# A change to a kernel

A Trainium2 kernel in raw Bass. Each change is traced through the code before it is run; then its result is given, and at the end why.

## The inputs

The reference program's inputs, by name, type and shape:

~~~text
x: float32 [128, 32, 256]
ctx_1024: float32 [128, 257, 256]
L0_xattn_Wq: float32 [256, 256]
L0_xattn_bq: float32 [256]
L0_xattn_Wk: float32 [256, 256]
L0_xattn_bk: float32 [256]
L0_xattn_Wv: float32 [256, 256]
L0_xattn_bv: float32 [256]
L0_xattn_Wo: float32 [256, 256]
L0_xattn_bo: float32 [256]
L0_attn_w_Q: float32 [256, 256]
L0_attn_w_K: float32 [256, 256]
L0_attn_w_V: float32 [256, 256]
L0_ffn_router_w: float32 [8, 256]
L0_ffn_w_gate: float32 [8, 512, 256]
L0_ffn_w_up: float32 [8, 512, 256]
L0_ffn_w_down: float32 [8, 256, 512]
L1_xattn_Wq: float32 [256, 256]
L1_xattn_Wo: float32 [256, 256]
L1_attn_W_qkv: float32 [256, 3072]
L1_attn_W_out: float32 [1024, 256]
L1_ffn_weight: float32 [256, 256]
~~~

## The kernel

This version passes the check below. Parts that the changes do not touch are left out, as marked.

~~~python
from contextlib import ExitStack
import numpy as np
import concourse.bass as bass
from concourse import mybir
F32 = mybir.dt.float32
F32R = mybir.dt.float32r
BF16 = mybir.dt.bfloat16
U32 = mybir.dt.uint32
ALU = mybir.AluOpType
ACT = mybir.ActivationFunctionType
AX_X = mybir.AxisListType.X
P = 128
B, T, D = 128, 32, 256
S = 257
S_EVEN = S + 1
KD = D // P
H = 16
BPG = P // T
G = B * T // P
GPS = 4
SG = G // GPS
BPS = BPG * GPS
HPH = H // KD
XD = D // H
HG = 4
HPG = H // HG
CHUNKS = [(0, 86), (86, 86), (172, 85)]
E, HID = 8, 512
KH = HID // P
D1 = 64
F1 = H * D1
LN_EPS = 1e-5
NEG_INF = -1e9
ROUND = 1.5 * 2.0 ** 23
class Program:
    def __init__(self, nc, stack):
        self.nc, self.stack = nc, stack
        self.sems, self.count, self.done = {}, {}, {}
        self.queues = {e: [] for e in ("tensor", "vector", "scalar", "gpsimd", "sync")}
        self.reached = {e: {} for e in self.queues}
    def do(self, engine, emit, done=None, inc=1):
        sem = None
        if done is not None:
            kind = done[0]
            if kind not in self.sems:
                self.sems[kind] = self.stack.enter_context(self.nc.semaphore(kind))
                self.count[kind] = 0
            self.count[kind] += inc
            assert done not in self.done, done
            self.done[done] = (kind, self.count[kind])
            sem = self.sems[kind]
        self.queues[engine].append((emit, sem, inc))
    def wait(self, engine, *names):
        self.queues[engine].append((None, names, 0))
# ... lines 55 to 71 left out
            def _(eng):
                self._emit("sync", eng)
            @block.gpsimd
            def _(eng):
                self._emit("gpsimd", eng)
            @block.scalar
            def _(eng):
                self._emit("scalar", eng)
            @block.vector
            def _(eng):
                self._emit("vector", eng)
            @block.tensor
            def _(eng):
                self._emit("tensor", eng)
    def dma(self, out, in_, done):
        self.do("sync", lambda e: e.dma_start(out, in_), done, 16)
    def matmul(self, out, lhsT, rhs, start=True, stop=True, done=None):
        self.do("tensor", lambda e: e.matmul(out, lhsT, rhs, start=start, stop=stop), done)
    def transpose(self, out, in_, ident, done=None):
        self.do("tensor", lambda e: e.transpose(out, in_, ident), done)
    def activation(self, out, in_, func, done=None, **kw):
        self.do("scalar", lambda e: e.activation(out, in_, func, **kw), done)
    def tensor_tensor(self, out, in0, in1, op, done=None, engine="vector"):
        self.do(engine, lambda e: e.tensor_tensor(out, in0, in1, op), done)
    def tensor_scalar(self, out, in0, s1, s2, op0, op1=None, done=None):
        if op1 is None:
            self.do("vector", lambda e: e.tensor_scalar(out, in0, s1, s2, op0), done)
        else:
            self.do("vector", lambda e: e.tensor_scalar(out, in0, s1, s2, op0, op1), done)
    def scalar_tensor_tensor(self, out, in0, scalar, in1, op0, op1, done=None):
        self.do("vector", lambda e: e.scalar_tensor_tensor(out=out, in0=in0, scalar=scalar, in1=in1,
                                                           op0=op0, op1=op1), done)
    def reduce(self, out, in_, op, done=None, **kw):
        self.do("vector", lambda e: e.tensor_reduce(out, in_, AX_X, op, **kw), done)
    def reciprocal(self, out, in_, done=None):
        self.do("vector", lambda e: e.reciprocal(out, in_), done)
    def copy(self, out, in_, done=None, engine="vector"):
        self.do(engine, lambda e: e.tensor_copy(out, in_), done)
    def memset(self, out, value, done=None, engine="vector"):
        self.do(engine, lambda e: e.memset(out, value), done)
    def split_product(self, out, lhs, rhs, pieces, done=None):
        steps = []
        for k in range(pieces):
            (lh, ll), (rh, rl) = lhs(k), rhs(k)
            steps += [(lh, rh), (lh, rl), (ll, rh)]
        for n, (a, b) in enumerate(steps):
            last = n == len(steps) - 1
            self.matmul(out, a, b, start=n == 0, stop=last, done=done if last else None)
class Split:
    def __init__(self, nc, stack, name, shape):
        self.hi = stack.enter_context(nc.sbuf_tensor(name + "_hi", shape, F32R))
        self.lo = stack.enter_context(nc.sbuf_tensor(name + "_lo", shape, F32R))
    def fill(self, p, src, at, name, ready, free=(), bias=None, lo_engine="vector"):
        hi, lo = at(self.hi), at(self.lo)
        p.wait("scalar", *ready, *free)
        if bias is None:
            p.activation(hi, src, ACT.Copy, done=("hi_" + name[0], *name[1:]))
        else:
            p.activation(hi, src, ACT.Identity, bias=bias, done=("hi_" + name[0], *name[1:]))
        p.wait(lo_engine, *ready, *free, ("hi_" + name[0], *name[1:]))
        if bias is None:
            p.tensor_tensor(lo, src, hi.bitcast(F32), ALU.subtract, ("lo_" + name[0], *name[1:]), lo_engine)
        else:
            p.scalar_tensor_tensor(lo, src, bias, hi.bitcast(F32), ALU.add, ALU.subtract,
                                   done=("lo_" + name[0], *name[1:]))
    def pair(self, at):
        return at(self.hi), at(self.lo)
def both(kind, *rest):
    return ("hi_" + kind, *rest), ("lo_" + kind, *rest)
class Banks:
    def __init__(self, tiles):
        self.tiles, self.readers, self.n = tiles, [()] * len(tiles), 0
    def take(self, readers):
        slot = self.n % len(self.tiles)
        self.n += 1
        free, self.readers[slot] = self.readers[slot], readers
        return self.tiles[slot], free
class Weights:
    def __init__(self, p, nc, stack, tag, columns):
        self.p, self.nc, self.stack, self.tag = p, nc, stack, tag
        self.stage = stack.enter_context(nc.sbuf_tensor(f"stage_{tag}", [P, columns], F32))
        self.before = ()
    def load(self, name, dram):
        shape = list(dram.shape)
        n = int(np.prod(shape[1:]))
        w = Split(self.nc, self.stack, f"w_{name}_{self.tag}", [P, n])
        self.p.wait("sync", *self.before)
        self.p.dma(self.stage[:, 0:n], dram.rearrange("p a b -> p (a b)"), ("w_in", self.tag, name))
        w.fill(self.p, self.stage[:, 0:n], lambda t: t[:, :], ("w", self.tag, name),
               [("w_in", self.tag, name)])
        self.before = both("w", self.tag, name)
        w.ready = self.before
        w.width = shape[2]
        return w
def part(w, k, c0, c1):
    return w.pair(lambda t: t[:, k * w.width + c0:k * w.width + c1])
class LayerNorm:
    def __init__(self, p, nc, stack, tag, X, consts, dest):
        self.p, self.tag, self.X, self.consts, self.dest = p, tag, X, consts, dest
        t = lambda n, s: stack.enter_context(nc.sbuf_tensor(f"ln_{n}_{tag}", s, F32))
        self.stats = t("stats", [P, GPS, 6])
        self.mv = t("mean_var", [P, GPS, 2])
        self.var = t("var", [P, GPS])
        self.rstd = t("rstd", [P, GPS])
        self.xn = t("xn", [P, GPS, D])
    def normalise(self, s, ready):
# ... lines 178 to 185 left out
        p.tensor_scalar(self.var[:, :], self.mv[:, :, 1], LN_EPS, None, ALU.add, done=("ln_var", tag, s))
        p.wait("gpsimd", ("ln_var", tag, s))
        p.tensor_tensor(self.rstd[:, :], self.var[:, :], self.consts["minus_half"][:, :], ALU.pow,
                        done=("ln_rstd", tag, s), engine="gpsimd")
# ... lines 190 to 192 left out
        for j in range(GPS):
            p.tensor_scalar(self.xn[:, j, :], self.X[:, GPS * s + j, :], self.mv[:, j, 0:1],
                            self.rstd[:, j:j + 1], ALU.subtract, ALU.mult, done=("ln_xn", tag, s, j))
    def turn(self, s, banks, free):
        p, tag = self.p, self.tag
        for k in range(KD):
            bank, bank_free = banks.take(both("xT", tag, s, k))
            p.wait("tensor", ("ln_xn", tag, s, GPS - 1), *bank_free)
            for j in range(GPS):
                p.transpose(bank[:, j * P:(j + 1) * P], self.xn[:, j, k * P:(k + 1) * P],
                            self.consts["ident"][:, :], ("ln_T", tag, s, k) if j == GPS - 1 else None)
            self.dest.fill(p, bank[:, :], lambda t, k=k: self.at(t, s, k), ("xT", tag, s, k),
                           [("ln_T", tag, s, k)], free)
    def at(self, t, s, k):
        return t[:, k, :] if t.shape[2] == GPS * P else t[:, k, s * GPS * P:(s + 1) * GPS * P]
def cross_attention(p, nc, tag, X, ctx, consts, mats, biases, x_ready):
    with ExitStack() as stack:
        def sb(name, shape, dt=F32):
            return stack.enter_context(nc.sbuf_tensor(f"{name}_{tag}", shape, dt))
        def split(name, shape):
            return Split(nc, stack, f"{name}_{tag}", shape)
        loader = Weights(p, nc, stack, tag, KD * D)
# ... lines 215 to 217 left out
        all_weights = [r for m in w.values() for r in m.ready]
        xT = split("xT", [P, KD, GPS * P])
        ln = LayerNorm(p, nc, stack, tag, X, consts, xT)
        q32 = sb("q32", [P, GPS * P])
        qT = [split(f"qT{i}", [P, KD, GPS * P]) for i in range(2)]
        q_diag = [split(f"q_diag{i}", [P, KD, HPH * T]) for i in range(2)]
        ctx_in = [sb(f"ctx_in{i}", [P, KD, BPG, S]) for i in range(2)]
        ctxT = [split(f"ctxT{i}", [P, KD, S_EVEN]) for i in range(3)]
        kT = [split(f"kT{i}", [P, KD, S_EVEN]) for i in range(2)]
        v = [split(f"v{i}", [P, len(CHUNKS), D]) for i in range(3)]
        neg_max = [sb(f"neg_max{i}", [P, HG]) for i in range(2)]
        sums = [sb(f"sums{i}", [P, HG]) for i in range(2)]
        inv = [sb(f"inv{i}", [P, HG]) for i in range(2)]
        prob = [sb(f"prob{i}", [P, HG, S]) for i in range(2)]
        probT = [split(f"probT{i}", [P, len(CHUNKS), HG * P]) for i in range(3)]
        masked = sb("masked", [P, KD, HPH, T])
        attn32 = [sb(f"attn32{i}", [P, KD, P]) for i in range(2)]
        attnT = split("attnT", [P, KD, P])
        ps_score = stack.enter_context(nc.psum_tensor(f"ps_score_{tag}", [P, HG, 512], F32))
        probT_banks = Banks([stack.enter_context(nc.psum_tensor(f"ps_pT{i}_{tag}", [P, 512], F32))
                             for i in range(2)])
        banks = Banks([stack.enter_context(nc.psum_tensor(f"ps_{i}_{tag}", [P, 512], F32)) for i in range(2)])
        for i in range(3):
            for t in (ctxT[i].hi, ctxT[i].lo):
                p.memset(t[:, :, S:S_EVEN].bitcast(F32), 0.0, ("pad", tag, i, t.name))
        pads = [("pad", tag, i, t.name) for i in range(3) for t in (ctxT[i].hi, ctxT[i].lo)]
        bias_ready = []
        if biases:
            bq4 = sb("bq4", [P, KD])
            p.wait("vector", ("const_in",))
            p.tensor_scalar(bq4[:, :], biases["q"][:, :], XD ** -0.5, None, ALU.mult, done=("bq4", tag))
            bias_ready = [("bq4", tag)]
        def load_ctx(g):
            if g >= 2:
                p.wait("sync", *both("ctx", tag, (g - 1) * BPG - 1))
            p.dma(ctx_in[g % 2][:, :, :, :], ctx[g], (f"ctx_in{g % 2}", tag, g))
        def split_ctx(b):
            g, j = b // BPG, b % BPG
            free = [("k_ps", tag, b - 3, 1), ("v_ps", tag, b - 3, 1)] if b >= 3 else []
            ctxT[b % 3].fill(p, ctx_in[g % 2][:, :, j, :], lambda t: t[:, :, 0:S], ("ctx", tag, b),
                             [(f"ctx_in{g % 2}", tag, g)], free, lo_engine="gpsimd")
        def project_k(b, m):
            bank, free = banks.take(both("k", tag, b, m))
            p.wait("tensor", *both("ctx", tag, b), *free, *all_weights, *pads)
            p.split_product(bank[:, 0:S_EVEN], lambda k: part(w["k"], k, m * P, (m + 1) * P),
                            lambda k: ctxT[b % 3].pair(lambda t: t[:, k, :]), KD, ("k_ps", tag, b, m))
            old = [("score", tag, b - 2, HG - 1)] if b >= 2 else []
            kT[b % 2].fill(p, bank[:, 0:S_EVEN], lambda t: t[:, m, :], ("k", tag, b, m),
                           [("k_ps", tag, b, m)], old, biases["k"][:, m:m + 1] if biases else None)
        def project_v(b, n):
            cs = ([0, 1], [2])[n]
            bank, free = banks.take(both("v", tag, b, n))
            p.wait("tensor", *both("ctx", tag, b), *free)
            for c in cs:
                c0, sz = CHUNKS[c]
                p.split_product(bank[0:sz, (c - cs[0]) * D:(c - cs[0] + 1) * D],
                                lambda k: ctxT[b % 3].pair(lambda t: t[:, k, c0:c0 + sz]),
                                lambda k: part(w["v"], k, 0, D), KD,
                                ("v_ps", tag, b, n) if c == cs[-1] else None)
            old = [("pv", tag, b - 3)] if b >= 3 else []
            sz = CHUNKS[cs[0]][1]
            v[b % 3].fill(p, bank[0:sz, 0:len(cs) * D].rearrange("p (c d) -> p c d", d=D),
                          lambda t: t[0:sz, cs[0]:cs[-1] + 1, :], ("v", tag, b, n),
                          [("v_ps", tag, b, n)], old)
        def project_q(s):
            for m in range(KD):
                bank, free = banks.take((("q32", tag, s, m),))
                p.wait("tensor", *[r for k in range(KD) for r in both("xT", tag, s, k)], *free, *all_weights)
                p.split_product(bank[:, :], lambda k: part(w["q"], k, m * P, (m + 1) * P),
                                lambda k: xT.pair(lambda t: t[:, k, :]), KD, ("q_ps", tag, s, m))
                p.wait("vector", ("q_ps", tag, s, m), *bias_ready)
                if (s, m) != (0, 0):
                    p.wait("vector", *both("q", tag, *((s, 0) if m else (s - 1, 1))))
                p.tensor_scalar(q32[:, :], bank[:, :], XD ** -0.5, bq4[:, m:m + 1] if biases else 0.0,
                                ALU.mult, ALU.add, done=("q32", tag, s, m))
                old = [("q_diag_lo", tag, (s - 1) * BPS - 1)] if s >= 2 else []
                qT[s % 2].fill(p, q32[:, :], lambda t: t[:, m, :], ("q", tag, s, m), [("q32", tag, s, m)], old)
        def spread_q(b):
            s, j = b // BPS, b % BPS
            p.wait("gpsimd", *[r for m in range(KD) for r in both("q", tag, s, m)], ("const_in",))
            if b >= 2:
                p.wait("gpsimd", ("score", tag, b - 2, HG - 1))
            shape = [P, KD, HPH, T]
            mask = consts["head_rows"][:, :].unsqueeze(1).unsqueeze(3).to_broadcast(shape)
            for name, src, dst in (("q_diag_hi", qT[s % 2].hi, q_diag[b % 2].hi),
                                   ("q_diag_lo", qT[s % 2].lo, q_diag[b % 2].lo)):
                src = src[:, :, j * T:(j + 1) * T].bitcast(F32).unsqueeze(2).to_broadcast(shape)
                p.tensor_tensor(dst[:, :, :].rearrange("p m (h q) -> p m h q", q=T), src, mask, ALU.mult,
                                done=(name, tag, b), engine="gpsimd")
        def scores(b):
            for hg in range(HG):
                m, c0 = hg // 2, hg % 2 * P
                p.wait("tensor", ("q_diag_lo", tag, b), *both("k", tag, b, m))
                if b:
                    p.wait("tensor", ("exp", tag, b - 1, hg))
                p.split_product(ps_score[:, hg, 0:S_EVEN], lambda k: q_diag[b % 2].pair(lambda t: t[:, m, c0:c0 + P]),
                                lambda k: kT[b % 2].pair(lambda t: t[:, m, :]), 1, ("score", tag, b, hg))
        def find_max(b, n):
            p.wait("vector", ("score", tag, b, 2 * n + 1))
            if b >= 2:
                p.wait("vector", ("exp", tag, b - 2, HG - 1))
            p.reduce(neg_max[b % 2][:, 2 * n:2 * n + 2], ps_score[:, 2 * n:2 * n + 2, 0:S], ALU.max,
                     ("neg_max", tag, b, n), negate=True)
        def exponentials(b, n):
            if b >= 2:
                p.wait("scalar", ("prob_T", tag, b - 2, 2), ("inv", tag, b - 2))
            p.wait("scalar", ("neg_max", tag, b, n))
            for hg in (2 * n, 2 * n + 1):
                p.activation(prob[b % 2][:, hg, :], ps_score[:, hg, 0:S], ACT.Exp, ("exp", tag, b, hg),
                             bias=neg_max[b % 2][:, hg:hg + 1], accum_out=sums[b % 2][:, hg:hg + 1])
        def normalise(b):
            p.wait("vector", ("exp", tag, b, HG - 1))
            if b >= 2:
                p.wait("vector", ("prob", tag, b - 2, HG - 1))
            p.reciprocal(inv[b % 2][:, :], sums[b % 2][:, :], ("inv", tag, b))
            p.wait("vector", ("inv", tag, b))
            for hg in range(HG):
                t = prob[b % 2][:, hg, :]
                p.tensor_scalar(t, t, inv[b % 2][:, hg:hg + 1], None, ALU.mult, done=("prob", tag, b, hg))
        def turn_prob(b, c):
            bank, free = probT_banks.take(both("pT", tag, b, c))
            c0, sz = CHUNKS[c]
            p.wait("tensor", ("prob", tag, b, HG - 1), *free)
            for hg in range(HG):
                p.transpose(bank[0:sz, hg * P:(hg + 1) * P], prob[b % 2][:, hg, c0:c0 + sz],
                            consts["ident"][:, :], ("prob_T", tag, b, c) if hg == HG - 1 else None)
            old = [("pv", tag, b - 3)] if b >= 3 else []
            probT[b % 3].fill(p, bank[0:sz, :], lambda t: t[0:sz, c, :], ("pT", tag, b, c),
                              [("prob_T", tag, b, c)], old)
        def weigh_v(b):
            g, j = b // BPG, b % BPG
            bank, free = banks.take((("masked", tag, b),))
            p.wait("tensor", *free, *[r for c in range(3) for r in both("pT", tag, b, c)],
                   *[r for n in range(2) for r in both("v", tag, b, n)])
            for m in range(KD):
                cols = lambda t, c: t[0:CHUNKS[c][1], c, m * P:(m + 1) * P]
                rows = lambda t, c: t[0:CHUNKS[c][1], c, m * HPH * T:(m + 1) * HPH * T]
                p.split_product(bank[:, m * HPH * T:(m + 1) * HPH * T], lambda c: v[b % 3].pair(lambda t: cols(t, c)),
                                lambda c: probT[b % 3].pair(lambda t: rows(t, c)), len(CHUNKS),
                                ("pv", tag, b) if m == KD - 1 else None)
            shape = [P, KD, HPH, T]
            p.wait("vector", ("pv", tag, b), ("const_in",))
            if b:
                p.wait("vector", ("attn32", tag, b - 1))
            p.tensor_tensor(masked[:, :, :, :], bank[:, :].rearrange("p (m h q) -> p m h q", m=KD, q=T),
                            consts["head_rows"][:, :].unsqueeze(1).unsqueeze(3).to_broadcast(shape), ALU.mult,
                            done=("masked", tag, b))
            p.wait("vector", ("masked", tag, b))
            if g >= 2:
                p.wait("vector", *both("attn", tag, g - 2))
            p.reduce(attn32[g % 2][:, :, j * T:(j + 1) * T], masked[:, :, :, :].rearrange("p m h q -> p m q h"),
                     ALU.add, ("attn32", tag, b))
        def split_attn(g):
            old = [("o_ps", tag, g - 1)] if g else []
            if biases:
                for m in range(KD):
                    attnT.fill(p, attn32[g % 2][:, m, :], lambda t: t[:, m, :],
                               ("attn" if m == KD - 1 else "attn_0", tag, g),
                               [("attn32", tag, g * BPG + BPG - 1)], old, biases["v"][:, m:m + 1])
            else:
                attnT.fill(p, attn32[g % 2][:, :, :], lambda t: t[:, :, :], ("attn", tag, g),
                           [("attn32", tag, g * BPG + BPG - 1)], old)
        def project_out(g):
            bank, free = banks.take((("x_out", tag, g),))
            p.wait("tensor", *both("attn", tag, g), *free)
            p.split_product(bank[:, 0:D], lambda k: attnT.pair(lambda t: t[:, k, :]),
                            lambda k: part(w["o"], k, 0, D), KD, ("o_ps", tag, g))
            p.wait("vector", ("o_ps", tag, g))
            p.tensor_tensor(X[:, g, :], X[:, g, :], bank[:, 0:D], ALU.add, done=("x_out", tag, g))
            if biases:
                p.wait("gpsimd", ("x_out", tag, g))
                p.tensor_tensor(X[:, g, :], X[:, g, :], biases["o"][:, :], ALU.add, ("x_bias", tag, g), "gpsimd")
        def free_xT(s):
            return [("q_ps", tag, s - 1, KD - 1)] if s else []
        load_ctx(0)
        load_ctx(1)
        ln.normalise(0, [x_ready(0)])
        ln.turn(0, banks, free_xT(0))
        project_q(0)
        for b in range(2):
# ... lines 398 to 401 left out
        for i in range(B + 2):
# ... lines 403 to 407 left out
            if now:
# ... lines 409 to 411 left out
                exponentials(i, 0)
            if before:
                turn_prob(i - 1, 1)
            if i + 1 < B:
                project_k(i + 1, 1)
            if now:
                exponentials(i, 1)
                normalise(i)
            if i + 2 < B:
                split_ctx(i + 2)
                if (i + 3) % BPG == 0 and (i + 3) // BPG + 1 < G:
                    load_ctx((i + 3) // BPG + 1)
            if i >= 2:
                weigh_v(i - 2)
            if now:
                project_v(i, 0)
            if before:
                turn_prob(i - 1, 2)
            if now:
                project_v(i, 1)
            if i >= 2 and (i - 2) % BPG == BPG - 1:
                split_attn((i - 2) // BPG)
            if i >= 3 and (i - 3) % BPG == BPG - 1:
                project_out((i - 3) // BPG)
            s = i // BPS + 1
            if s < SG:
                if i % BPS == 4:
                    ln.normalise(s, [x_ready(s)])
                if i % BPS == 6:
                    ln.turn(s, banks, free_xT(s))
                if i % BPS == 8:
                    project_q(s)
# ... lines 444 to 447 left out
def attend(p, tag, g, qT, kT, v, dv, head_rows, tiles, scale, bound, ready):
    R = P // head_rows
    NH = H // R
# ... lines 451 to 486 left out
def weigh_self(p, tag, g, v, dv, head_rows, tiles):
    R = P // head_rows
    NH = H // R
    out, free = tiles["out"](g), tiles["out_free"](g)
    probT = tiles["probT"][g % 2]
    p.wait("tensor", ("s_probT", tag, g), *free)
    for h in range(H):
        c0 = (h % R * NH + h // R) * T
        for b in range(BPG):
            rows = slice(b * T, (b + 1) * T)
            p.matmul(out[rows, h, :], probT[rows, c0:c0 + T], v(g)[rows, h * dv:(h + 1) * dv],
                     done=("s_pv", tag, g) if (h, b) == (H - 1, BPG - 1) else None)
def by_head(ap, R):
    return ap.rearrange("p (r n) -> p n r", r=R)
def self_attention_0(p, nc, X, consts, mats):
    tag = "s0"
    with ExitStack() as stack:
        def sb(name, shape, dt=F32):
            return stack.enter_context(nc.sbuf_tensor(f"{name}_{tag}", shape, dt))
        PADW = H * T
        NT = PADW // P
# ... lines 508 to 518 left out
        add = [sb(f"add{i}", [P, D]) for i in range(2)]
        ps_score = stack.enter_context(nc.psum_tensor(f"ps_score_{tag}", [P, NT, 512], F32))
        ps_out = stack.enter_context(nc.psum_tensor(f"ps_out_{tag}", [P, 2, 512], F32))
        banks = Banks([stack.enter_context(nc.psum_tensor(f"ps_{i}_{tag}", [P, 512], F32)) for i in range(2)])
        NH = H // NT
# ... lines 524 to 527 left out
        cols = lambda a: (lambda g: a[g // GPS % 2][:, :, g % GPS * P:(g % GPS + 1) * P])
        qg, kg, vg = cols(qT), cols(kT), lambda g: v[g % 2]
        def project(s, name, m):
            dst = {"q": qT, "k": kT}[name][s % 2]
            kind = f"s_{name}T"
            bank, free = banks.take(((kind, tag, s, m),))
            p.wait("tensor", *[r for k in range(KD) for r in both("xT", tag, s, k)], *free, *ready_w)
            p.split_product(bank[:, :], lambda k: part(w[name], k, m * P, (m + 1) * P),
                            lambda k: xT[s % 2].pair(lambda a: a[:, k, :]), KD, (kind + "_ps", tag, s, m))
            p.wait("scalar", (kind + "_ps", tag, s, m))
            if s >= 2:
                p.wait("scalar", ("s_score", tag, (s - 1) * GPS - 1))
            p.activation(dst[:, m, :], bank[:, :], ACT.Copy, (kind, tag, s, m))
        def project_v(g):
            s, j = g // GPS, g % GPS
            bank, free = banks.take((("s_v", tag, g),))
            p.wait("tensor", *[r for k in range(KD) for r in both("xT", tag, s, k)], *free, *ready_w)
            p.split_product(bank[:, 0:D], lambda k: xT[s % 2].pair(lambda a: a[:, k, j * P:(j + 1) * P]),
                            lambda k: part(w["v"], k, 0, D), KD, ("s_v_ps", tag, g))
            p.wait("scalar", ("s_v_ps", tag, g))
            if g >= 2:
                p.wait("scalar", ("s_pv", tag, g - 2))
            p.activation(v[g % 2][:, :], bank[:, 0:D], ACT.Copy, ("s_v", tag, g))
        def finish(g):
            shape = [P, H, XD]
            p.wait("vector", ("s_pv", tag, g), ("s_inv", tag, g))
            if g >= 2:
                p.wait("vector", ("s_x", tag, g - 2))
            inv = by_head(t["inv"][g % 2][:, :], NT)
            p.tensor_tensor(add[g % 2][:, :].rearrange("p (n r d) -> p n r d", r=NT, d=XD),
                            t["out"](g).rearrange("p (n r) d -> p n r d", r=NT),
                            inv.unsqueeze(3).to_broadcast([P, NH, NT, XD]), ALU.mult, ("s_out", tag, g))
            p.wait("gpsimd", ("s_out", tag, g))
            p.tensor_tensor(X[:, g, :], X[:, g, :], add[g % 2][:, :], ALU.add, ("s_x", tag, g), "gpsimd")
        def prepare(s):
            free = [("s_qT_ps", tag, s - 2, NT - 1), ("s_kT_ps", tag, s - 2, NT - 1),
                    ("s_v_ps", tag, (s - 1) * GPS - 1)] if s >= 2 else []
            ln.dest = xT[s % 2]
            ln.normalise(s, [])
            ln.turn(s, banks, free)
        def scores(g):
            s = g // GPS
            ready = [(f"s_{n}T", tag, s, m) for n in "qk" for m in range(NT)]
            attend(p, tag, g, qg, kg, vg, XD, T, t, XD ** -0.5, None, ready)
# ... lines 572 to 591 left out
def experts(p, nc, X, consts, mats):
    tag = "moe"
    with ExitStack() as outer:
        xT = Split(nc, outer, f"xT_{tag}", [P, KD, B * T])
        share = outer.enter_context(nc.sbuf_tensor("share", [P, G, E], F32))
        with ExitStack() as stack:
            def sb(name, shape, dt=F32):
                return stack.enter_context(nc.sbuf_tensor(f"{name}_{tag}", shape, dt))
# ... lines 600 to 608 left out
            banks = Banks([stack.enter_context(nc.psum_tensor(f"ps_{i}_{tag}", [P, 512], F32)) for i in range(4)])
            for s in range(SG):
                ln.normalise(s, [])
                ln.turn(s, banks, [])
                bank, free = banks.take((("logitT", s),))
                p.wait("tensor", *[r for k in range(KD) for r in both("xT", tag, s, k)], *free, *router.ready)
                p.split_product(bank[0:E, :], lambda k: part(router, k, 0, E),
                                lambda k: xT.pair(lambda t: t[:, k, s * GPS * P:(s + 1) * GPS * P]), KD,
# ... lines 617 to 666 left out
        with ExitStack() as stack:
            def sb(name, shape, dt=F32):
                return stack.enter_context(nc.sbuf_tensor(f"{name}_{tag}", shape, dt))
            WN = KD * HID
# ... lines 671 to 676 left out
            gate_banks, up_banks, y_banks = (
                Banks([stack.enter_context(nc.psum_tensor(f"ps_{n}{i}_{tag}", [P, 512], F32)) for i in range(c)])
                for n, c in (("gate", 2), ("up", 2), ("y", 4)))
            NS = E * SG
            def load(e):
                for i, n in enumerate(names):
                    if e:
                        p.wait("sync", *both(f"w_{n}", e - 1))
                    p.dma(stage[:, i, :], mats[n][e].rearrange("p a b -> p (a b)"), (f"w_{n}_in", e))
            def split_w(e, i):
                n = names[i]
                old = [("y_ps", (e - 1) * SG - 1, GPS - 1)] if e >= 2 else []
                w[e % 2][n].fill(p, stage[:, i, :], lambda t: t[:, :], (f"w_{n}", e), [(f"w_{n}_in", e)], old)
            def gate_up(n, h):
# ... lines 691 to 694 left out
                for name, bk in (("gate", gate_banks), ("up", up_banks)):
                    bank, free = bk.take(readers[name])
                    p.wait("tensor", *both(f"w_{name}", e), *free)
                    p.split_product(bank[:, :], lambda k: w[e % 2][name].pair(
                        lambda t: t[:, k * HID + h * P:k * HID + (h + 1) * P]),
# ... lines 700 to 703 left out
                if before[0] >= 0:
                    p.wait("scalar", ("hid32", *before))
                p.activation(silu[i][:, :], got["gate"][:, :], ACT.Silu, ("silu", n, h))
                p.wait("vector", ("silu", n, h), ("up_ps", n, h))
                if before[0] >= 0:
                    p.wait("vector", *both("hid", *before))
                p.tensor_tensor(hid32[i][:, :], got["up"][:, :], silu[i][:, :], ALU.mult, ("hid32", n, h))
                old = [("y_ps", n - 2, GPS - 1)] if n >= 2 else []
                hid[n % 2].fill(p, hid32[i][:, :], lambda t: t[:, h, :], ("hid", n, h), [("hid32", n, h)], old)
            def down(n, j):
                e, s = n // SG, n % SG
                g = s * GPS + j
                bank, free = y_banks.take((("y", n, j),))
                p.wait("tensor", *both("hid", n, KH - 1), *both("w_down", e), *free)
                p.split_product(bank[:, 0:D], lambda k: hid[n % 2].pair(lambda t: t[:, k, j * P:(j + 1) * P]),
                                lambda k: w[e % 2]["down"].pair(lambda t: t[:, k * D:(k + 1) * D]), KH,
# ... lines 720 to 742 left out
def self_attention_1(p, nc, X, consts, mats):
    tag = "s1"
    with ExitStack() as stack:
        def sb(name, shape, dt=F32):
            return stack.enter_context(nc.sbuf_tensor(f"{name}_{tag}", shape, dt))
# ... lines 748 to 753 left out
        HB = 512 // D1
        NB = F1 // 512
# ... lines 756 to 764 left out
        R = P // D1
        NH = H // R
        ps_score = stack.enter_context(nc.psum_tensor(f"ps_score_{tag}", [P, R, 512], F32))
        ps_out = stack.enter_context(nc.psum_tensor(f"ps_out_{tag}", [P, F1], F32))
        banks = Banks([stack.enter_context(nc.psum_tensor(f"ps_{i}_{tag}", [P, 512], F32)) for i in range(4)])
# ... lines 770 to 774 left out
        def project(g, i, c):
# ... lines 776 to 778 left out
            bank, free = banks.take(readers)
            p.wait("tensor", *[r for k in range(KD) for r in both("xT", tag, s, k)], *free, *ready_w)
            p.split_product(bank[:, :], lambda k: xT.pair(lambda a: a[:, k, j * P:(j + 1) * P]),
                            lambda k: part(wqkv[i], k, c * 512, (c + 1) * 512), KD, ("s_qkv_ps", tag, g, i, c))
# ... lines 783 to 791 left out
            old, turns["n"] = turns.get(e, []), turns["n"] + 1
            p.wait("vector", ("s_qkv_ps", tag, g, i, c), ("const_in",), *old)
            p.tensor_tensor(turned[e][:, :, :], b3, cos, ALU.mult, ("turned", tag, g, i, c))
            for a in range(2):
                sin = consts["sin"][:, a::2].unsqueeze(1).to_broadcast([P, HB, D1 // 2])
                p.tensor_tensor(swapped[e][:, :, a::2], b3[:, :, 1 - a::2], sin, ALU.mult, (f"swap{a}", tag, g, i, c))
            p.wait("gpsimd", ("turned", tag, g, i, c), ("swap1", tag, g, i, c))
            if old:
                p.wait("gpsimd", turns[("T", e)])
            p.tensor_tensor(rot[e][:, :, :], turned[e][:, :, :], swapped[e][:, :, :], ALU.add,
                            ("rot", tag, g, i, c), "gpsimd")
# ... lines 803 to 818 left out
        def scores(g):
            ready = [("s_qkT", tag, g, 1, NB - 1), ("s_qkT", tag, g, 0, NB - 1)]
            attend(p, tag, g, lambda g: qT[g % 2], lambda g: kT[g % 2], None, D1, D1, t, D1 ** -0.5,
                   consts["causal"][:, :], ready)
        def finish(g):
            p.wait("vector", ("s_pv", tag, g), ("s_inv", tag, g))
            if g:
                p.wait("vector", ("attn_T", tag, g - 1, NB - 1))
            inv = by_head(t["inv"][g % 2][:, :], R)
            p.tensor_tensor(attn[:, :].rearrange("p (n r d) -> p n r d", r=R, d=D1),
                            t["out"](g).rearrange("p (n r) d -> p n r d", r=R),
                            inv.unsqueeze(3).to_broadcast([P, NH, R, D1]), ALU.mult, ("s_out", tag, g))
        def project_out(g):
            for c in range(NB):
                bank, free = banks.take(both("s_attnT", tag, g, c))
                p.wait("tensor", ("s_out", tag, g), *free)
                for n in range(4):
                    p.transpose(bank[:, n * P:(n + 1) * P], attn[:, c * 512 + n * P:c * 512 + (n + 1) * P],
                                consts["ident"][:, :], ("attn_T", tag, g, c) if n == 3 else None)
                old = [("s_o_ps", tag, g - 1)] if g else []
                attnT.fill(p, bank[:, :], lambda a: a[:, c * 512:(c + 1) * 512], ("s_attnT", tag, g, c),
                           [("attn_T", tag, g, c)], old)
        def add_out(g):
            bank, free = banks.take((("s_x", tag, g),))
            p.wait("tensor", *[r for c in range(NB) for r in both("s_attnT", tag, g, c)], *free)
            p.split_product(bank[:, 0:D], lambda k: attnT.pair(lambda a: a[:, k * P:(k + 1) * P]),
                            lambda k: part(wout, k, 0, D), F1 // P, ("s_o_ps", tag, g))
            p.wait("vector", ("s_o_ps", tag, g))
            p.tensor_tensor(X[:, g, :], X[:, g, :], bank[:, 0:D], ALU.add, ("s_x", tag, g))
# ... lines 848 to 877 left out
def bit_linear(p, nc, X, consts, mats, out):
    tag = "bit"
    with ExitStack() as stack:
        def sb(name, shape, dt=F32):
            return stack.enter_context(nc.sbuf_tensor(f"{name}_{tag}", shape, dt))
# ... lines 883 to 887 left out
        var, rstd, top, inv, back = (sb(n, [P, G]) for n in ("var", "rstd", "top", "inv", "back"))
# ... lines 889 to 891 left out
        ps_sum = stack.enter_context(nc.psum_tensor(f"ps_sum_{tag}", [P, 512], F32))
        turn_banks, y_banks = (
            Banks([stack.enter_context(nc.psum_tensor(f"ps_{n}{i}_{tag}", [P, 512], F32)) for i in range(2)])
# ... lines 895 to 916 left out
        p.tensor_scalar(var[:, :], mv[:, :, 1], LN_EPS, None, ALU.add, done=("bit_var",))
        p.wait("gpsimd", ("bit_var",))
        p.tensor_tensor(rstd[:, :], var[:, :], consts["minus_half"][:, 0:1].to_broadcast([P, G]), ALU.pow,
                        ("bit_rstd",), "gpsimd")
# ... lines 921 to 941 left out
        def product(g):
# ... lines 943 to 960 left out
            if g % GPS == GPS - 1:
                s = g // GPS
                p.wait("sync", ("bit_x", g))
                p.dma(out[:, s * GPS:(s + 1) * GPS, :], X[:, s * GPS:(s + 1) * GPS, :], ("stored", s))
        for g in range(G + 1):
            if g < G:
                quantise(g)
            if g:
                product(g - 1)
        p.wait("sync", ("stored", SG - 1))
        p.run()
def build(nc, a, out, phases=(1, 2, 3, 4, 5, 6)):
    with ExitStack() as stack:
        def sb(name, shape):
            return stack.enter_context(nc.sbuf_tensor(name, shape, F32))
        p = Program(nc, stack)
        X = sb("X", [P, G, D])
        consts = {n: sb("const_" + n, list(a["c_" + n].shape)) for n in
                  ("ident", "head_rows", "causal", "cos", "sin", "numbers", "ones", "minus_half")}
        biases = {n: sb("bias_" + n, [P, KD] if n != "o" else [P, D]) for n in "qkvo"}
        for n, t in consts.items():
            p.dma(t[:, :], a["c_" + n], ("const", n))
        for n, t in biases.items():
            src = a["b_" + n]
            p.dma(t[:, :], src.partition_broadcast(P) if n == "o" else src, ("const", "bias_" + n))
        p.done[("const_in",)] = ("const", p.count["const"])
        for s in range(SG):
            p.dma(X[:, s * GPS:(s + 1) * GPS, :], a["x"][:, s * GPS:(s + 1) * GPS, :], (f"x_in{s}",))
        for e in ("tensor", "vector", "scalar", "gpsimd"):
            p.wait(e, ("const_in",))
        if 1 in phases:
            cross_attention(p, nc, "x0", X, a["ctx"], consts, {n: a["x0_" + n] for n in "qkvo"}, biases,
                            lambda s: (f"x_in{s}",))
        else:
# ... lines 995 to 1007 left out
        else:
            p.dma(out, X[:, :, :], ("stored", 0))
            p.wait("sync", ("stored", 0))
            p.run()
def tables():
    rows = np.arange(P)
    position = rows % T
    freqs = 1.0 / 10000.0 ** (np.arange(0, D1, 2) / D1)
    angle = (np.arange(T)[:, None].astype(np.float32) * freqs[None, :].astype(np.float32))[position]
    sin = np.repeat(np.sin(angle), 2, axis=1)
    sin[:, 0::2] *= -1.0
    big = np.finfo(np.float32).max
    out = {
        "c_ident": np.eye(P),
        "c_head_rows": (rows[:, None] // XD == np.arange(HPH)[None, :]),
        "c_causal": np.where(position[:, None] >= np.arange(T)[None, :], big, NEG_INF),
        "c_cos": np.repeat(np.cos(angle), 2, axis=1),
        "c_sin": sin,
        "c_numbers": np.tile(np.arange(E), (P, 1)),
        "c_ones": np.ones((P, P)),
        "c_minus_half": np.full((P, GPS), -0.5),
    }
    return {n: np.ascontiguousarray(t, dtype=np.float32) for n, t in out.items()}
def lay_out(i):
    def pieces(m):
        return m.reshape(m.shape[0] // P, P, m.shape[1]).transpose(1, 0, 2)
    def padded(m):
        wide = np.zeros((D, H, T), m.dtype)
        wide[:, :, :XD] = m.reshape(D, H, XD)
        return wide.reshape(D, H * T)
    a = {
        "x": i["x"].reshape(G, P, D).transpose(1, 0, 2),
        "ctx": i["ctx_1024"].transpose(0, 2, 1).reshape(G, BPG, KD, P, S).transpose(0, 3, 2, 1, 4),
        "x0_q": pieces(i["L0_xattn_Wq"].T), "x0_k": pieces(i["L0_xattn_Wk"].T),
        "x0_v": pieces(i["L0_xattn_Wv"].T), "x0_o": pieces(i["L0_xattn_Wo"].T),
# ... lines 1043 to 1056 left out
def kernel(**inputs):
    import concourse.bacc as _bacc
    from concourse.bass_utils import run_bass_kernel_spmd as _run
    nc = _bacc.Bacc("TRN2", target_bir_lowering=False, num_devices=1)
    arrays = {**lay_out({n: np.asarray(t) for n, t in inputs.items()}), **tables()}
    aps = {n: nc.dram_tensor(n, t.shape, F32, kind="ExternalInput").ap() for n, t in arrays.items()}
    out = nc.dram_tensor("out", (P, G, D), F32, kind="ExternalOutput").ap()
    build(nc, aps, out)
    r = _run(nc, [arrays], core_ids=[0])
    return r.results[0]["out"].transpose(1, 0, 2).reshape(B, T, D)
~~~

## The check

Each version is built for the chip and then run in the instruction-level simulator with its race detector on. The run must end, and the outputs must be finite and agree with the reference within bounds. A version can fail by a data race, a semaphore race, a deadlock, NaN or inf, wrong values, a read of memory that it has not written, or a refusal by the build. The simulator fills memory that was never written with NaN and refuses most reads of bytes that still belong to an earlier tile. The race detector takes semaphore waits and drains, with what follows from them, as order. Queue order serves between TensorE's matmuls and transposes, except in the row-tile case below; on another engine it does not order a compute instruction's write after an earlier compute instruction's read, whatever the distance. It also counts as data races, when nothing orders them, two engines on one PSUM bank and 32-partition quadrant, reads included; two matmuls from different row tiles of one tiling mode into one bank and quadrant; and two Pool instructions in which different Q7 cores both read or both write the same 16 partitions, the cores being counted from each operand's start partition. A wait on an engine's compute instruction covers its earlier compute instructions. Most reads of SBUF or PSUM bytes last written under another tensor's name are refused, padding included.

## Change 1, to the kernel above

~~~diff
--- before.py
+++ after.py
@@ -24,7 +24,8 @@
 XD = D // H
 HG = 4
 HPG = H // HG
-CHUNKS = [(0, 86), (86, 86), (172, 85)]
+CHUNKS = S // P
+assert S == CHUNKS * P + 1
 E, HID = 8, 512
 KH = HID // P
 D1 = 64
@@ -224,13 +225,19 @@
         ctx_in = [sb(f"ctx_in{i}", [P, KD, BPG, S]) for i in range(2)]
         ctxT = [split(f"ctxT{i}", [P, KD, S_EVEN]) for i in range(3)]
         kT = [split(f"kT{i}", [P, KD, S_EVEN]) for i in range(2)]
-        v = [split(f"v{i}", [P, len(CHUNKS), D]) for i in range(3)]
+        v = [split(f"v{i}", [P, CHUNKS, D]) for i in range(3)]
         neg_max = [sb(f"neg_max{i}", [P, HG]) for i in range(2)]
         sums = [sb(f"sums{i}", [P, HG]) for i in range(2)]
         inv = [sb(f"inv{i}", [P, HG]) for i in range(2)]
         prob = [sb(f"prob{i}", [P, HG, S]) for i in range(2)]
-        probT = [split(f"probT{i}", [P, len(CHUNKS), HG * P]) for i in range(3)]
+        probT = [split(f"probT{i}", [P, CHUNKS, HG * P]) for i in range(3)]
         masked = sb("masked", [P, KD, HPH, T])
+        ctx_last = split("ctx_last", [P, KD, BPG])
+        v_row = sb("v_row", [BPG, D])
+        v_last = sb("v_last", [P, KD, BPG])
+        p_last = sb("p_last", [P, HG, BPG])
+        last_spread = sb("last_spread", [P, HG * BPG, T])
+        last_part = sb("last_part", [P, KD, BPG, T])
         attn32 = [sb(f"attn32{i}", [P, KD, P]) for i in range(2)]
         attnT = split("attnT", [P, KD, P])
         ps_score = stack.enter_context(nc.psum_tensor(f"ps_score_{tag}", [P, HG, 512], F32))
@@ -249,11 +256,11 @@
             bias_ready = [("bq4", tag)]
         def load_ctx(g):
             if g >= 2:
-                p.wait("sync", *both("ctx", tag, (g - 1) * BPG - 1))
+                p.wait("sync", *both("ctx", tag, (g - 1) * BPG - 1), *both("ctx_last", tag, g - 2))
             p.dma(ctx_in[g % 2][:, :, :, :], ctx[g], (f"ctx_in{g % 2}", tag, g))
         def split_ctx(b):
             g, j = b // BPG, b % BPG
-            free = [("k_ps", tag, b - 3, 1), ("v_ps", tag, b - 3, 1)] if b >= 3 else []
+            free = [("k_ps", tag, b - 3, 1), ("v_ps", tag, b - 3)] if b >= 3 else []
             ctxT[b % 3].fill(p, ctx_in[g % 2][:, :, j, :], lambda t: t[:, :, 0:S], ("ctx", tag, b),
                              [(f"ctx_in{g % 2}", tag, g)], free, lo_engine="gpsimd")
         def project_k(b, m):
@@ -264,21 +271,73 @@
             old = [("score", tag, b - 2, HG - 1)] if b >= 2 else []
             kT[b % 2].fill(p, bank[:, 0:S_EVEN], lambda t: t[:, m, :], ("k", tag, b, m),
                            [("k_ps", tag, b, m)], old, biases["k"][:, m:m + 1] if biases else None)
-        def project_v(b, n):
-            cs = ([0, 1], [2])[n]
-            bank, free = banks.take(both("v", tag, b, n))
+        def project_v(b):
+            bank, free = banks.take(both("v", tag, b))
             p.wait("tensor", *both("ctx", tag, b), *free)
-            for c in cs:
-                c0, sz = CHUNKS[c]
-                p.split_product(bank[0:sz, (c - cs[0]) * D:(c - cs[0] + 1) * D],
-                                lambda k: ctxT[b % 3].pair(lambda t: t[:, k, c0:c0 + sz]),
+            for c in range(CHUNKS):
+                p.split_product(bank[:, c * D:(c + 1) * D],
+                                lambda k: ctxT[b % 3].pair(lambda t: t[:, k, c * P:(c + 1) * P]),
                                 lambda k: part(w["v"], k, 0, D), KD,
-                                ("v_ps", tag, b, n) if c == cs[-1] else None)
+                                ("v_ps", tag, b) if c == CHUNKS - 1 else None)
             old = [("pv", tag, b - 3)] if b >= 3 else []
-            sz = CHUNKS[cs[0]][1]
-            v[b % 3].fill(p, bank[0:sz, 0:len(cs) * D].rearrange("p (c d) -> p c d", d=D),
-                          lambda t: t[0:sz, cs[0]:cs[-1] + 1, :], ("v", tag, b, n),
-                          [("v_ps", tag, b, n)], old)
+            v[b % 3].fill(p, bank[:, :].rearrange("p (c d) -> p c d", d=D), lambda t: t[:, :, :], ("v", tag, b),
+                          [("v_ps", tag, b)], old)
+        def split_last(g):
+            old = [("last_v_ps", tag, g - 1)] if g else []
+            ctx_last.fill(p, ctx_in[g % 2][:, :, :, S - 1], lambda t: t[:, :, :], ("ctx_last", tag, g),
+                          [(f"ctx_in{g % 2}", tag, g)], old, lo_engine="gpsimd")
+        def project_last(g):
+            bank, free = banks.take((("v_row", tag, g),))
+            p.wait("tensor", *both("ctx_last", tag, g), *free)
+            p.split_product(bank[0:BPG, 0:D], lambda k: ctx_last.pair(lambda t: t[:, k, :]),
+                            lambda k: part(w["v"], k, 0, D), KD, ("last_v_ps", tag, g))
+            p.wait("scalar", ("last_v_ps", tag, g))
+            if g:
+                p.wait("scalar", ("v_last_T", tag, g - 1))
+            p.activation(v_row[:, :], bank[0:BPG, 0:D], ACT.Copy, ("v_row", tag, g))
+        def turn_last(g):
+            bank, free = banks.take((("v_last", tag, g),))
+            p.wait("tensor", ("v_row", tag, g), *free)
+            for m in range(KD):
+                p.transpose(bank[:, m * BPG:(m + 1) * BPG], v_row[:, m * P:(m + 1) * P],
+                            consts["ident"][0:BPG, 0:BPG], ("v_last_T", tag, g) if m == KD - 1 else None)
+            p.wait("scalar", ("v_last_T", tag, g))
+            if g:
+                p.wait("scalar", ("last_part", tag, g - 1))
+            p.activation(v_last[:, :, :], bank[:, 0:KD * BPG].rearrange("p (m b) -> p m b", b=BPG), ACT.Copy,
+                         ("v_last", tag, g))
+        def keep_last(b):
+            g, j = b // BPG, b % BPG
+            p.wait("gpsimd", ("prob", tag, b, HG - 1))
+            if g:
+                p.wait("gpsimd", ("last_spread", tag, g - 1))
+            p.copy(p_last[:, :, j], prob[b % 2][:, :, S - 1], ("p_last", tag, b), "gpsimd")
+        def spread_last(g):
+            shape = [P, HG * BPG, T]
+            p.wait("gpsimd", ("p_last", tag, g * BPG + BPG - 1))
+            if g:
+                p.wait("gpsimd", ("last_ps", tag, g - 1))
+            p.tensor_tensor(last_spread[:, :, :], p_last[:, :, :].rearrange("p h b -> p (h b)").unsqueeze(2).to_broadcast(shape),
+                            consts["same_query"][:, :].unsqueeze(1).to_broadcast(shape), ALU.mult,
+                            ("last_spread", tag, g), "gpsimd")
+        def add_last(g):
+            bank, free = banks.take((("last_part", tag, g),))
+            p.wait("tensor", ("last_spread", tag, g), *free)
+            for m in range(KD):
+                for n in range(HG // KD):
+                    hg = m * (HG // KD) + n
+                    last = n == HG // KD - 1
+                    p.matmul(bank[:, m * P:(m + 1) * P], consts["head_sum"][:, n * P:(n + 1) * P],
+                             last_spread[:, hg * BPG:(hg + 1) * BPG, :], start=n == 0, stop=last,
+                             done=("last_ps", tag, g) if last and m == KD - 1 else None)
+            shape = [P, KD, BPG, T]
+            p.wait("vector", ("last_ps", tag, g), ("v_last", tag, g))
+            p.tensor_tensor(last_part[:, :, :, :], bank[:, 0:KD * P].rearrange("p (m b q) -> p m b q", b=BPG, q=T),
+                            v_last[:, :, :].unsqueeze(3).to_broadcast(shape), ALU.mult, ("last_part", tag, g))
+            p.wait("vector", ("last_part", tag, g), ("attn32", tag, g * BPG + BPG - 1))
+            whole = attn32[g % 2][:, :, :].rearrange("p m n -> p (m n)")
+            p.tensor_tensor(whole, whole, last_part[:, :, :, :].rearrange("p m b q -> p (m b q)"), ALU.add,
+                            ("attn_sum", tag, g))
         def project_q(s):
             for m in range(KD):
                 bank, free = banks.take((("q32", tag, s, m),))
@@ -320,7 +379,7 @@
                      ("neg_max", tag, b, n), negate=True)
         def exponentials(b, n):
             if b >= 2:
-                p.wait("scalar", ("prob_T", tag, b - 2, 2), ("inv", tag, b - 2))
+                p.wait("scalar", ("prob_T", tag, b - 2, CHUNKS - 1), ("p_last", tag, b - 2), ("inv", tag, b - 2))
             p.wait("scalar", ("neg_max", tag, b, n))
             for hg in (2 * n, 2 * n + 1):
                 p.activation(prob[b % 2][:, hg, :], ps_score[:, hg, 0:S], ACT.Exp, ("exp", tag, b, hg),
@@ -336,24 +395,23 @@
                 p.tensor_scalar(t, t, inv[b % 2][:, hg:hg + 1], None, ALU.mult, done=("prob", tag, b, hg))
         def turn_prob(b, c):
             bank, free = probT_banks.take(both("pT", tag, b, c))
-            c0, sz = CHUNKS[c]
             p.wait("tensor", ("prob", tag, b, HG - 1), *free)
             for hg in range(HG):
-                p.transpose(bank[0:sz, hg * P:(hg + 1) * P], prob[b % 2][:, hg, c0:c0 + sz],
+                p.transpose(bank[:, hg * P:(hg + 1) * P], prob[b % 2][:, hg, c * P:(c + 1) * P],
                             consts["ident"][:, :], ("prob_T", tag, b, c) if hg == HG - 1 else None)
             old = [("pv", tag, b - 3)] if b >= 3 else []
-            probT[b % 3].fill(p, bank[0:sz, :], lambda t: t[0:sz, c, :], ("pT", tag, b, c),
+            probT[b % 3].fill(p, bank[:, :], lambda t: t[:, c, :], ("pT", tag, b, c),
                               [("prob_T", tag, b, c)], old)
         def weigh_v(b):
             g, j = b // BPG, b % BPG
             bank, free = banks.take((("masked", tag, b),))
-            p.wait("tensor", *free, *[r for c in range(3) for r in both("pT", tag, b, c)],
-                   *[r for n in range(2) for r in both("v", tag, b, n)])
+            p.wait("tensor", *free, *[r for c in range(CHUNKS) for r in both("pT", tag, b, c)],
+                   *both("v", tag, b))
             for m in range(KD):
-                cols = lambda t, c: t[0:CHUNKS[c][1], c, m * P:(m + 1) * P]
-                rows = lambda t, c: t[0:CHUNKS[c][1], c, m * HPH * T:(m + 1) * HPH * T]
+                cols = lambda t, c: t[:, c, m * P:(m + 1) * P]
+                rows = lambda t, c: t[:, c, m * HPH * T:(m + 1) * HPH * T]
                 p.split_product(bank[:, m * HPH * T:(m + 1) * HPH * T], lambda c: v[b % 3].pair(lambda t: cols(t, c)),
-                                lambda c: probT[b % 3].pair(lambda t: rows(t, c)), len(CHUNKS),
+                                lambda c: probT[b % 3].pair(lambda t: rows(t, c)), CHUNKS,
                                 ("pv", tag, b) if m == KD - 1 else None)
             shape = [P, KD, HPH, T]
             p.wait("vector", ("pv", tag, b), ("const_in",))
@@ -373,10 +431,10 @@
                 for m in range(KD):
                     attnT.fill(p, attn32[g % 2][:, m, :], lambda t: t[:, m, :],
                                ("attn" if m == KD - 1 else "attn_0", tag, g),
-                               [("attn32", tag, g * BPG + BPG - 1)], old, biases["v"][:, m:m + 1])
+                               [("attn_sum", tag, g)], old, biases["v"][:, m:m + 1])
             else:
                 attnT.fill(p, attn32[g % 2][:, :, :], lambda t: t[:, :, :], ("attn", tag, g),
-                           [("attn32", tag, g * BPG + BPG - 1)], old)
+                           [("attn_sum", tag, g)], old)
         def project_out(g):
             bank, free = banks.take((("x_out", tag, g),))
             p.wait("tensor", *both("attn", tag, g), *free)
@@ -424,12 +482,20 @@
             if i >= 2:
                 weigh_v(i - 2)
             if now:
-                project_v(i, 0)
-            if before:
-                turn_prob(i - 1, 2)
+                project_v(i)
+            g, j = i // BPG, i % BPG
             if now:
-                project_v(i, 1)
+                if j == 1:
+                    split_last(g)
+                if j == 2:
+                    project_last(g)
+                if j == 3:
+                    turn_last(g)
+                keep_last(i)
+            if i >= 1 and (i - 1) % BPG == BPG - 1:
+                spread_last((i - 1) // BPG)
             if i >= 2 and (i - 2) % BPG == BPG - 1:
+                add_last((i - 2) // BPG)
                 split_attn((i - 2) // BPG)
             if i >= 3 and (i - 3) % BPG == BPG - 1:
                 project_out((i - 3) // BPG)
@@ -976,7 +1042,7 @@
         p = Program(nc, stack)
         X = sb("X", [P, G, D])
         consts = {n: sb("const_" + n, list(a["c_" + n].shape)) for n in
-                  ("ident", "head_rows", "causal", "cos", "sin", "numbers", "ones", "minus_half")}
+                  ("ident", "head_rows", "causal", "cos", "sin", "numbers", "ones", "minus_half", "same_query", "head_sum")}
         biases = {n: sb("bias_" + n, [P, KD] if n != "o" else [P, D]) for n in "qkvo"}
         for n, t in consts.items():
             p.dma(t[:, :], a["c_" + n], ("const", n))
@@ -1025,6 +1091,8 @@
         "c_sin": sin,
         "c_numbers": np.tile(np.arange(E), (P, 1)),
         "c_ones": np.ones((P, P)),
+        "c_same_query": position[:, None] == np.arange(T)[None, :],
+        "c_head_sum": np.concatenate([4 * n + rows[:, None] // T == rows[None, :] // XD for n in range(HG // KD)], 1),
         "c_minus_half": np.full((P, GPS), -0.5),
     }
     return {n: np.ascontiguousarray(t, dtype=np.float32) for n, t in out.items()}
~~~

### Trace

1. Hunks in order.
 - `CHUNKS` becomes the integer 2, with an assert that 257 == 2*128 + 1.
 - `v` and `probT` shrink to 2 chunks. New SBUF: `ctx_last`, `v_row`, `v_last`, `p_last`, `last_spread`, `last_part`.
 - `load_ctx` adds a wait on `ctx_last`; `split_ctx` waits on `("v_ps", tag, b - 3)`.
 - `project_v(b)` takes one bank. New functions: `split_last`, `project_last`, `turn_last`, `keep_last`, `spread_last`, `add_last`.
 - `exponentials` waits on chunk 1's `prob_T` and on `p_last`. `turn_prob` and `weigh_v` use full 128-row chunks.
 - `split_attn` waits on `attn_sum`. The main loop calls the new functions.
 - Two constants, `same_query` and `head_sum`, are added to `build` and `tables`.

2. Names. Does any old name still get waited on? `("v_ps", tag, b, n)` and `both("v", tag, b, n)` are now `("v_ps", tag, b)` and `both("v", tag, b)` at both writer and waiter. `turn_prob(i - 1, 2)` is removed, and `exponentials` now waits on `("prob_T", tag, b - 2, CHUNKS - 1)`, which is c = 1, still issued by the printed `turn_prob(i - 1, 1)`. The call for c = 0 lies in left-out lines that the diff does not alter. The names agree.

3. Space. `v` loses 3*2*256*4 = 6144 bytes per partition and `probT` loses 3*2*512*4 = 12288. The new tiles cost about 64 + 1024 + 32 + 64 + 2048 + 1024 = 4256 bytes, so this phase shrinks. The two constants add 128 + 1024 = 1152 bytes to every phase; totals of the other phases rest on left-out lines and cannot be formed. PSUM here stays at 4 + 2 + 2 = 8 banks.

4. Arithmetic of the last key. Score partition p of group hg holds head 4*hg + p//32 and query p%32. `last_spread[p, hg*4+b, q]` is `p_last[p, hg, b]` where p%32 == q. `head_sum` block n has ones where 4n + p//32 == d//16, so the product at (d, b, q) is the probability of d's head within half m, with hg = 2m + n. It is multiplied by `v_last[d, m, b]` and added to `attn32[d, m, b*32+q]`. The layout of `attn32` is m, then j*T + q, which matches. The values are right if the order works.

5. `project_v`, b = 0. Chunk 0 writes `bank[:, 0:256]`, chunk 1 writes `bank[:, 256:512]`. The start of chunk 1's group clears the bank's bits, not its data; the Trainium skill, in PSUM — Partial Sum Buffer, says `first_mm` clears bits only. Chunk 0's group has already finished, so nothing of it is lost.

6. PSUM takers. `project_last` names `("v_row", tag, g)` as reader, `turn_last` names `("v_last", tag, g)`, `add_last` names `("last_part", tag, g)`. Each is the single engine instruction that reads the bank, and the next taker puts those names in `*free` on the tensor queue. Within `add_last` both groups (m = 0, 1) run on TensorE and VectorE reads after `("last_ps", tag, g)`. GpSimd touches only SBUF in `keep_last` and `spread_last`, so no Pool operand is in PSUM.

7. `ctx_in` release. `load_ctx(2)`, queued at i = 1, waits for `both("ctx_last", tag, 0)`, issued by `split_last(0)` at i = 1 on scalar and gpsimd, not on sync. The sync queue stalls until then without holding those two. `split_last(1)` at i = 5 waits for `("last_v_ps", tag, 0)`, issued at i = 2. That direction is sound.

8. `v_row` and `v_last`. `project_last(1)` at i = 6 waits for `v_last_T` of group 0, issued at i = 3. `turn_last(1)` at i = 7 waits for `("last_part", tag, 0)`, issued by `add_last(0)` at i = 5, since (5-2) % 4 == 3. Both waits look backwards in the queues.

9. `p_last`, group 0. At i = 0 to 3, `keep_last(i)` has g = 0 and waits only for `("prob", tag, i, 3)`. `normalise(i)` on VectorE precedes it, so column j is written each trip. No `spread_last` is called: at i = 1, 2, 3 the test `(i - 1) % BPG == BPG - 1` gives 0, 1, 2 against 3.

10. `p_last`, i = 4. Which comes first on the Pool queue, the reader of group 0 or the writer of group 1? The loop runs `if now:` first, and its last line is `keep_last(i)`. There g = 4 // 4 = 1, so `p.wait("gpsimd", ("last_spread", tag, g - 1))` appends a wait for `("last_spread", tag, 0)` and then the copy. Only afterwards does `if i >= 1 and (i - 1) % BPG == BPG - 1:` hold (3 == 3) and call `spread_last(0)`.

11. `spread_last(0)` issues its multiply with `("last_spread", tag, 0), "gpsimd"`, appended to `queues["gpsimd"]` behind the wait of step 10. It is the only instruction carrying that name, and the first of semaphore kind `last_spread`, so its target is 1 while the count is 0. The Pool stream would reach the wait, find 0, and never arrive at the instruction that makes it 1.

12. Could the wait vanish? `_emit` is among the left-out lines, and `reached` hints that already satisfied waits are skipped; nothing on gpsimd has reached 1 for this kind. Same-engine waits are used for real elsewhere, as in `p.wait("vector", ("masked", tag, b))` before the reduce that reads `masked`, so they are meant to be emitted. No other engine increments `last_spread`.

13. Spread of the stall. `add_last(0)` at i = 5 waits on the tensor queue for `("last_spread", tag, 0)`; `exponentials(6, 0)` waits for `("p_last", tag, 4)`, the blocked copy; later `spread_q` and the lo halves in `split_ctx` sit on gpsimd behind it. Every engine would run dry, on any timing.

14. Remaining places. `exponentials` waits on `p_last` two batches back, so overwriting `prob[b % 2]` is covered. `last_spread` rewrite waits for `last_ps` of g - 1, and `attn_sum` is ordered after `attn32` on VectorE. In `turn_last` the transposes take 4-row input with `ident[0:BPG, 0:BPG]`, both from partition 0. Nothing earlier to stop the build shows in the printed lines.

15. Weighing. The self-wait on gpsimd at i = 4 is certain on every schedule, and no possible fault was found ahead of it. The forecast is a deadlock: `keep_last(4)` would wait for `("last_spread", tag, 0)`, which the same queue holds behind it.

Verdict before the run: it deadlocks (chance of passing: 3 in 100).

### Result

The version deadlocked.

~~~text
DeadlockException: Deadlock detected!
simulate(): machine quiescent with 49 timeline(s) still parked — deadlock:
  core 0 I-10153: parked on SemWait { wait: SyncWait { sync_type: semaphore, id: 134, ant_name: Some("lo_k"), wait_mode: sem_ge_imm, wait_value: Some(13), wait_reg: None }, receive_overhead_ns: 29 }
  core 0 I-1881: parked on SemWait { wait: SyncWait { sync_type: semaphore, id: 136, ant_name: Some("neg_max"), wait_mode: sem_ge_imm, wait_value: Some(11), wait_reg: None }, receive_overhead_ns: 8 }
~~~

## Trying a fix

Steps 10 and 11 found it: keep_last(4) waits on gpsimd ahead of spread_last(0). The neg_max wait for 11 is batch 5, n = 0, and lo_k 13 is batch 6, m = 0; both fit a halt downstream of the stopped Pool queue, likely through spread_q(5).

~~~diff
--- before.py
+++ after.py
@@ -485,4 +485,6 @@
                 project_v(i)
             g, j = i // BPG, i % BPG
+            if i >= 1 and (i - 1) % BPG == BPG - 1:
+                spread_last((i - 1) // BPG)
             if now:
                 if j == 1:
@@ -493,6 +495,4 @@
                     turn_last(g)
                 keep_last(i)
-            if i >= 1 and (i - 1) % BPG == BPG - 1:
-                spread_last((i - 1) // BPG)
             if i >= 2 and (i - 2) % BPG == BPG - 1:
                 add_last((i - 2) // BPG)
~~~

At i = 4 the Pool queue now holds the multiply of group 0 before the wait for it, and the copy into column 0 follows. The multiply needs p_last of batch 3, queued at i = 3, and from group 1 on last_ps of the group before, queued at an earlier trip. No tile or bank is added. The remaining risk is a race or wrong value that the deadlock hid after group 0; the printed waits show none. Chance of passing: 88 in 100.

The patched version passed the check.

The run confirms that `spread_last(0)` had to be queued before `keep_last(4)`; it does not prove behaviour on a chip, where the patched version was not run. The patch cures the fault with no added wait, gives up no part of the change, and no other printed place shows the slip. The try's "likely through spread_q(5)" guesses at left-out lines. The call of `ln.normalise` at i = 4 offers a likelier route.

## Why change 1 failed

The rule comes from the code: each engine has one queue, emitted in order, so an increment must precede a same-queue wait for it. Before the change there was no `p_last` buffer, so the Pool queue held no such pair.

The message shows victims, and the chain to them is likely through VectorE. `ln.normalise(s, [x_ready(s)])`, called with s = 1 at i = 4 after `keep_last(4)`, queues its `ln_rstd` power on Pool behind the stopped wait, and the `xn` instructions on VectorE need it. The wait for it and the call of `find_max` are in left-out lines, so the link cannot be recounted. With VectorE held there, the maxima and lo halves of the next trip never come.

A chip would hang too (not run): the Trainium skill, in Debugging Trainium Hangs, names unsatisfiable semaphore waits as a cause of hangs.

The trace in hindsight. Steps 10 and 11 decided it, and they hold. The recount agrees: 4256 bytes of new tiles, 6144 and 12288 saved, and a `last_spread` target of 1. Step 13's waits exist, but the scalar wait that the message prints is an earlier one than the step lists: it is in `exponentials(5, 0)` rather than `exponentials(6, 0)`. Step 12 rested partly on left-out `_emit`, and step 2 on the unprinted call of `turn_prob` for chunk 0. The patched version differs from the failing one only in where `spread_last` is called, so its pass shows that the new arithmetic, bank reuse and space hold in the simulator.

To carry over. When a step is added to an unrolled loop with a reuse wait for an instruction on the same engine, trace the first trip that queues that wait (here the first trip of the second group) and check that the instruction waited for is queued before it.
